# A change to a kernel

A Trainium2 kernel in raw Bass. Each change is traced through the code before it is run; then its result is given, and at the end why.

## The inputs

The reference program's inputs, by name, type and shape:

~~~text
L0_attn_x: float32 [4, 512, 128]
L0_attn_W_in: float32 [128, 128]
L0_attn_b_in: float32 [128]
L0_attn_log_A: float32 [128]
L0_attn_B_vec: float32 [128]
L0_attn_C: float32 [128, 128]
L0_attn_D: float32 [128]
L0_ffn_w_gate: float32 [352, 128]
L0_ffn_w_up: float32 [352, 128]
L0_ffn_w_down: float32 [128, 352]
L1_attn_Wq: float32 [128, 1024]
L1_attn_Wk: float32 [128, 1024]
L1_attn_Wv: float32 [128, 1024]
L1_attn_pre_proj: float32 [16, 16]
L1_attn_post_proj: float32 [16, 16]
L1_attn_mem_k: float32 [16, 16, 64]
L1_attn_mem_v: float32 [16, 16, 64]
L1_attn_Wo: float32 [1024, 128]
L1_attn_bo: float32 [128]
L1_ffn_w12: float32 [8, 256, 128]
L1_ffn_w3: float32 [8, 128, 128]
L1_ffn_shared_w1: float32 [512, 128]
L1_ffn_shared_w2: float32 [512, 128]
L1_ffn_shared_w3: float32 [128, 512]
L1_ffn_router_w: float32 [8, 128]
L1_ffn_expert_bias: float32 [8]
~~~

## The kernel

This version passes the check below. Parts that the changes do not touch are left out, as marked.

~~~python
import concourse.bass as bass
from concourse import mybir
from contextlib import ExitStack
F32 = mybir.dt.float32
I32 = mybir.dt.int32
BF16 = mybir.dt.bfloat16
ALU = mybir.AluOpType
ACT = mybir.ActivationFunctionType
AX = mybir.AxisListType
P = 128
B, T, D = 4, 512, 128
TT = T // P
FI, QB = 352, 16
FCH = [(0, 128), (128, 128), (256, 96)]
H, DH, MEM, TOPK = 16, 64, 16, 64
C = H * DH // P
NE, RH, SH = 8, 128, 4
UNITS = NE + SH
W = MEM + T
NT = [MEM + P * (t + 1) for t in range(TT)]
OFF = [sum(NT[:t]) for t in range(TT)]
STOT = sum(NT)
HEADS = B * H
TURNS = [[(t, 0) for t in range(TT)], [(t, 1) for t in range(1, TT)], [(2, 2), (3, 2), (3, 3)]]
DOWN = 2.0 ** -64
HIDDEN = -2.0 ** -4
LOW = -3e38
REST = 0x7FFFFFFF
WIN = 8
AIM = TOPK - 0.5
GAIN = 0.7
BELOW = -16.0
SAMPLE = (48, 128)
EPS = 1e-5
def mix_jobs():
    return iter(range(10))
def unit(i):
    return divmod(i, UNITS)
def mixed_layers_kernel(nc, xT, W_in, b_in, log_A, B_vec, Cm, Dv, w_gate, w_up, w_down, WqT, WkT, WvT,
                        pre, post, memkT, memvT, Wo, bo, w12T, w3T, s1T, s2T, s3T, rwT, ebias, steer, outT):
    ctx = ExitStack()
    with ctx:
        def sb(name, shape, dt=F32):
            return ctx.enter_context(nc.sbuf_tensor(name, shape, dt))
        def pb(name, cols):
            return ctx.enter_context(nc.psum_tensor(name, [P, cols], F32))
        names = {}
        def sem(name):
            if name not in names:
                names[name] = ctx.enter_context(nc.semaphore(name))
            return names[name]
        ident = sb("ident", [P, P])
# ... lines 53 to 56 left out
        earlier = sb("earlier", [P, NE, NE])
# ... lines 58 to 77 left out
        AT = sb("AT", [P, H, D])
        G = sb("G", [P, H, MEM])
# ... lines 80 to 96 left out
        turned = sb("turned", [P, 7, T])
        hqT = turned[:, 0:6, :].rearrange("p (a k) n -> p a k n", a=2)
        diag = turned[:, 0:B, :]
        Y = [sb(f"Y{i}", [P, W]) for i in range(2)]
        U_st = [turned[:, 3 + i, :].rearrange("p (t d) -> p t d", t=TT) for i in range(2)]
        PT = [turned[:, i, 0:P * len(TURNS[i])] for i in range(3)]
        mem_w = sb("mem_w", [P, TT, H, MEM])
        memT = turned[:, 5:7, :]
        Sx = [sb(f"Sx{i}", [P, TT, W]) for i in range(2)]
        Ex = [sb(f"Ex{i}", [P, TT, W]) for i in range(2)]
# ... lines 107 to 110 left out
        def tiles_of(flat):
            return [flat[:, OFF[t]:OFF[t] + NT[t]] for t in range(TT)]
# ... lines 113 to 116 left out
        cf = [sb(f"cf{i}", [P, 5, TT]) for i in range(2)]
        moved = sb("moved", [P, TT])
        nthr = [[sb(f"nthr{i}_{k}", [P, TT]) for k in range(2)] for i in range(2)]
        signs = [sb(f"signs{i}", [P, TT]) for i in range(2)]
        over = [sb(f"over{i}", [P, TT]) for i in range(2)]
        unread = [sb(f"unread{i}", [P, STOT], BF16) for i in range(2)]
        away = sb("away", [P, TT])
        away2 = sb("away2", [P, TT])
        flips = sb("flips", [P, TT], I32)
# ... lines 126 to 131 left out
        hits = sb("hits", [1, 1 + TT], I32)
# ... lines 133 to 136 left out
        rinv = [sb(f"rinv{i}", [P, TT]) for i in range(2)]
        RT = B * TT
# ... lines 139 to 148 left out
        bA = pb("bA", 512)
        bBC = pb("bBC", 1024)
        bI = pb("bI", 512)
        bE = pb("bE", 512)
# ... lines 153 to 156 left out
        turn_banks = [bF, bG, bI]
        scores_in = [bA[:, 0:NT[0]], bA[:, OFF[1]:OFF[1] + NT[1]], bBC[:, 0:NT[2]], bBC[:, 512 - MEM:1024]]
        hits_in = bA[0:1, 512 - TT * WIN:512]
        octo = quad + [bE[:, :], bF[:, :], bG[:, :], bH[:, :]]
        block = ctx.enter_context(nc.Block())
        mm = nc.tensor.matmul
# ... lines 163 to 178 left out
        LOADED = {k: 16 * len(v) for k, v in loads.items()}
        @block.sync
        def _(sp):
            for b in range(B):
                sp.dma_start(xr[:, b, :], xT[b, :, :]).then_inc(sem(f"x_loaded{b}"), 16)
            for key in ("w_small", "w_qk", "w_fp4", "w_vo", "w_moe"):
                for dst, src in loads[key]:
                    sp.dma_start(dst, src).then_inc(sem(key), 16)
            for b in range(B):
                sp.wait_ge(sem("out_ready"), b + 1)
                sp.dma_start(outT[b, :, :], xc[:, b, :]).then_inc(sem("stored"), 16)
            sp.wait_ge(sem("stored"), 16 * B)
        @block.tensor
        def _(pe):
# ... lines 193 to 211 left out
            def means(q, sequences):
                for b in sequences:
                    if q == 0:
                        pe.wait_ge(sem(f"x_loaded{b}"), 16)
                    elif q < 3:
                        pe.wait_ge(sem("res_ready"), B * (q - 1) + b + 1)
                    else:
                        pe.wait_ge(sem("sum_taken"), b + 1)
                    mm(quad[b], mean_w[:, :], xr[:, b, :], start=True, stop=True).then_inc(sem("ln_mean"), 1)
            def deviations(q):
                for b in range(B):
                    pe.wait_ge(sem("ln_sq"), B * q + b + 1)
                    for t in range(TT):
                        last = mm(quad[b][:, t:t + 1], sq[:, b, t * P:t * P + P], mean_w[:, 0:1], start=True, stop=True)
                    last.then_inc(sem("ln_var"), 1)
                for b in range(B):
                    pe.wait_ge(sem("ln_diag"), B * q + b + 1)
                    mm(quad[b], ones_w[:, :], diag[:, b, :], start=True, stop=True).then_inc(sem("ln_wide"), 1)
# ... lines 230 to 268 left out
            def gate_up(b):
                pe.wait_ge(sem("xqT_copied"), b + 1)
                for t in range(TT):
                    i = TT * b + t
                    if i >= 2:
                        pe.wait_ge(sem("h_tok_done"), i - 1)
                    mm(quad[i % 2][:, 0:FI], sq[:, b, t * P:t * P + P], guT[:, 0, :], start=True, stop=True)
                    mm(quad[2 + i % 2][:, 0:FI], sq[:, b, t * P:t * P + P], guT[:, 1, :], start=True, stop=True).then_inc(sem("gu_done"), 1)
# ... lines 277 to 298 left out
            def keys(g):
                b, h = divmod(g, H)
                if g >= 4:
                    pe.wait_ge(sem("u_copied"), g - 3)
                elif g:
                    pe.wait_ge(sem("y_copied"), g)
                mm(bE[:, :], AT[:, h, :], xn[:, b, :], start=True, stop=True).then_inc(sem("y_done"), 1)
            def projected(g):
                b, h = divmod(g, H)
                pe.wait_ge(sem("y_copied"), min(g + 4, HEADS))
                for jt in range(TT):
                    done = mm(bE[:, jt * P:jt * P + P], xn[:, b, jt * P:jt * P + P], Bw[:, h, :], start=True, stop=True)
                done.then_inc(sem("projected"), 1)
            def scores(g):
                b, h = divmod(g, H)
                k = Y[g % 2]
                pe.wait_ge(sem("g_staged"), g + 1)
                pe.wait_ge(sem("y_copied"), g + 1)
                if g:
                    pe.wait_ge(sem("fetched"), TT * (g - 1) + 2)
                for t in range(TT):
                    x_t = xn[:, b, t * P:t * P + P]
                    if t == 2 and g:
                        pe.wait_ge(sem("fetched"), TT * g)
                    if t < 3:
                        last = mm(scores_in[t], x_t, k[:, 0:NT[t]], start=True, stop=True)
                    else:
                        mm(scores_in[3][:, 0:MEM], x_t, k[:, 0:MEM], start=True, stop=True).then_inc(sem("s_done"), 1)
                        last = mm(scores_in[3][:, MEM:W], x_t, k[:, MEM:W], start=True, stop=True)
                    if t in (1, 3):
                        last.then_inc(sem("s_done"), 1)
            def turn_weights(g):
                for i in (2, 1, 0):
                    pe.wait_ge(sem("normed"), TT * g + (2, 3, 4)[2 - i])
                    for k, (t, jt) in enumerate(TURNS[i]):
                        a = MEM + jt * P
                        last = nc.tensor.transpose(turn_banks[i][:, k * P:k * P + P], Ex[g % 2][:, t, a:a + P], ident[:, :])
                    last.then_inc(sem(f"turned{i}"), 1)
            def values(g):
                b, h = divmod(g, H)
                u = U_st[g % 2]
                pe.wait_ge(sem("u_copied"), g + 1)
                if h == 0 and b:
                    pe.wait_ge(sem("sum_taken"), b)
                for i in (2, 1, 0) if h else (0, 1, 2):
                    pe.wait_ge(sem(f"pt_copied{i}"), g + 1)
                    if i < 2:
                        last = mm(bH[:, i * P:T], u[:, i, :], PT[i], start=h + i == 0, stop=False)
                    else:
                        mm(bH[:, 2 * P:T], u[:, 2, :], PT[2][:, 0:2 * P], start=False, stop=False)
                        last = mm(bH[:, 3 * P:T], u[:, 3, :], PT[2][:, 2 * P:3 * P], start=False, stop=False)
                last.then_inc(sem("pv_done"), 1)
            def found(g):
                pe.wait_ge(sem("pick_ready"), g + 1)
                mm(hits_in, ones_w[:, 0:1], pick[:, :, :], start=True, stop=True).then_inc(sem("hits_ready"), 1)
            def memory_values(b):
                pe.wait_ge(sem("mem_ready"), H * (b + 1))
                for i in range(2):
                    bank = turn_banks[1 + i]
                    for t in range(TT):
                        last = nc.tensor.transpose(bank[:, t * P:t * P + P], mem_w[:, t, 8 * i:8 * i + 8, :], ident[:, :])
                    last.then_inc(sem("memT_done"), 1)
                for i in range(2):
                    pe.wait_ge(sem("memT_copied"), 2 * b + i + 1)
                    last = mm(bH[:, :], Um[:, i, :], memT[:, i, :], start=False, stop=i == 1)
                last.then_inc(sem("att_done"), 1)
            pe.wait_ge(sem("ln_out"), 3 * B)
            for g in range(-4, HEADS + 1):
                if 0 <= g + 2 < HEADS:
                    scores(g + 2)
                if 0 <= g < HEADS:
                    found(g)
                if g == HEADS:
                    pe.wait_ge(sem("fetched"), TT * HEADS)
                    pe.wait_ge(sem("hits_read"), HEADS)
                    means(3, range(B - 1))
                if 0 <= g - 1:
                    turn_weights(g - 1)
                if 0 <= g < HEADS:
                    projected(g)
                if 0 <= g - 1:
                    values(g - 1)
                    if g % H == 0:
                        memory_values(g // H - 1)
                if g + 4 < HEADS:
                    keys(g + 4)
            means(3, (B - 1,))
            deviations(3)
            for b in range(B):
                pe.wait_ge(sem("ln_out"), 3 * B + b + 1)
                for t in range(TT):
                    last = mm(bH[:, (TT * b + t) * NE:(TT * b + t + 1) * NE], xn[:, b, t * P:t * P + P], rw_s[:, :], start=True, stop=True)
            last.then_inc(sem("route_done"), 1)
            def up(i):
                b, u = unit(i)
                if i >= 2:
# ... lines 395 to 403 left out
                mm(quad[i % 2], w1, xn[:, b, :], start=True, stop=True)
                mm(quad[2 + i % 2], w2, xn[:, b, :], start=True, stop=True).then_inc(sem("mo_up"), 1)
                if u == SH - 2:
                    pe.wait_ge(sem("gates_ready"), b + 1)
# ... lines 408 to 423 left out
        def _(act):
            cp = ACT.Copy
            jobs = mix_jobs()
            def mix_copy(k=1):
                for _ in range(k):
                    j = next(jobs)
                    act.wait_ge(sem("mix_done"), j + 1)
                    four = bH[:, :].rearrange("p (h d) -> p h d", h=4)
                    if j < 4:
# ... lines 433 to 440 left out
            def squares(q, sequences):
                for b in sequences:
                    act.wait_ge(sem("ln_xc"), B * q + b + 1)
                    nc.scalar.activation(sq[:, b, :], xc[:, b, :], ACT.Square).then_inc(sem("ln_sq"), 1)
            def diagonals(q):
                for b in range(B):
                    act.wait_ge(sem("ln_inv"), B * q + b + 1)
                    nc.scalar.activation(rstd[:, TT * b:TT * b + TT], rstd[:, TT * b:TT * b + TT], ACT.Sqrt)
                    act.drain()
                    for t in range(TT):
                        last = nc.scalar.activation(diag[:, b, t * P:t * P + P], ident[:, :], cp, scale=rstd[:, TT * b + t:TT * b + t + 1])
                    last.then_inc(sem("ln_diag"), 1)
            act.wait_ge(sem("ident_ready"), 1)
            squares(0, range(B))
            diagonals(0)
            act.wait_ge(sem("w_small"), LOADED["w_small"])
            nc.scalar.activation(negA[:, :], vecs[:, 1:2], ACT.Exp).then_inc(sem("expA"), 1)
            act.wait_ge(sem("bB_ready"), 1)
            for b in range(B):
                act.wait_ge(sem("u_done"), b + 1)
                nc.scalar.activation(sq[:, b, :], quad[b], ACT.Identity, scale=vecs[:, 2:3], bias=bB[:, :]).then_inc(sem("scan_in_ready"), 1)
            mix_copy(3)
            act.wait_ge(sem("w4_turned"), 1)
            for i in range(2):
                nc.scalar.activation(guT[:, i, :], quad[i][:, 0:FI], cp)
# ... lines 466 to 470 left out
            for b in range(B):
                act.wait_ge(sem("xt_done"), b + 1)
                nc.scalar.activation(xc[:, b, :], quad[b], cp).then_inc(sem("x_tok_ready"), 1)
            mix_copy(1)
            for b in range(B):
                act.wait_ge(sem("xqT_done"), b + 1)
                nc.scalar.activation(sq[:, b, :], octo[4 + b % 3], cp).then_inc(sem("xqT_copied"), 1)
                if b < 2:
                    mix_copy(1)
            def silus(b):
                for i in range(TT * b, TT * b + TT):
                    act.wait_ge(sem("gu_done"), i + 1)
                    nc.scalar.activation(hsilu[:, i % 2, :], quad[i % 2][:, 0:FI], ACT.Silu).then_inc(sem("hsilu_ready"), 1)
            silus(0)
            mix_copy(1)
            for b in range(B):
# ... lines 487 to 489 left out
                for k, (o, n) in enumerate(FCH):
                    act.wait_ge(sem("hqT_done"), 3 * b + k + 1)
                    nc.scalar.activation(hqT[0:n, b % 2, k, :], octo[4 + k][0:n, :], cp).then_inc(sem("hqT_copied"), 1)
            squares(2, range(B))
            diagonals(2)
            def key_copy(g):
                act.wait_ge(sem("y_done"), g + 1)
                if g >= 2:
                    act.wait_ge(sem("s_done"), 3 * (g - 1))
                nc.scalar.activation(Y[g % 2][:, MEM:W], bE[:, :], cp).then_inc(sem("y_copied"), 1)
            def tally(g, i):
                if i == 0:
                    act.wait_ge(sem("fetched"), TT * (g + 1))
                act.wait_ge(sem(f"nthr{i}_ready"), g + 1)
                bias = cf[g % 2][:, 0, :] if i == 0 else nthr[g % 2][0][:, :]
                for t in range(TT):
                    last = nc.scalar.activation(unread[0][:, OFF[t]:OFF[t] + NT[t]], Sx[g % 2][:, t, 0:NT[t]], ACT.Sign, bias=bias[:, t:t + 1],
                                                accum_out=signs[i][:, t:t + 1])
                last.then_inc(sem(f"tallied{i}"), 1)
            def count(g):
                act.wait_ge(sem("nthr2_ready"), g + 1)
                for t in range(TT):
                    last = nc.scalar.activation(unread[1][:, OFF[t]:OFF[t] + NT[t]], Sx[g % 2][:, t, 0:NT[t]], ACT.Sign, bias=nthr[g % 2][1][:, t:t + 1],
                                                accum_out=over[g % 2][:, t:t + 1])
                last.then_inc(sem("counted"), 1)
            def weigh(g):
                if g >= 2:
                    act.wait_ge(sem("turned0"), g - 1)
                    act.wait_ge(sem("mem_ready"), g - 1)
                act.wait_ge(sem("nmax_ready"), g + 1)
                for t in range(TT):
                    nc.scalar.activation(Ex[g % 2][:, t, 0:NT[t]], Sx[g % 2][:, t, 0:NT[t]], ACT.Exp,
                                         bias=nmax[g % 2][:, t:t + 1], scale=1 / DOWN).then_inc(sem("exp_done"), 1)
            def turned_copy(g, i):
                act.wait_ge(sem(f"turned{i}"), g + 1)
                if g:
                    act.wait_ge(sem("pv_done"), g)
                nc.scalar.activation(PT[i], turn_banks[i][:, 0:P * len(TURNS[i])], cp).then_inc(sem(f"pt_copied{i}"), 1)
            def memory_copies(b):
                for i in range(2):
                    act.wait_ge(sem("memT_done"), 2 * b + i + 1)
                    nc.scalar.activation(memT[:, i, :], turn_banks[1 + i][:, :], cp).then_inc(sem("memT_copied"), 1)
            for g in range(-3, HEADS + 1):
                if 0 <= g + 1 < HEADS:
                    tally(g + 1, 0)
                if g + 3 < HEADS:
                    key_copy(g + 3)
                if g >= HEADS:
                    squares(3, range(B - 1))
                if 0 <= g - 1:
                    turned_copy(g - 1, 2)
                if 0 <= g + 1 < HEADS:
                    tally(g + 1, 1)
                    weigh(g + 1)
                    count(g + 1)
                if g > 0 and g % H == 0:
                    memory_copies(g // H - 1)
            squares(3, (B - 1,))
            diagonals(3)
            act.wait_ge(sem("route_done"), 1)
            nc.scalar.activation(score[:, :, :], bH[:, 0:RT * NE].rearrange("p (t e) -> p t e", t=RT), ACT.Sigmoid).then_inc(sem("score_ready"), 1)
            for i in range(B * UNITS):
                b, u = unit(i)
                act.wait_ge(sem("mo_up"), i + 1)
                if i >= 2:
                    act.wait_ge(sem("mo_ready"), i - 1)
                nc.scalar.activation(mo_s[:, i % 2, :], quad[i % 2], ACT.Silu).then_inc(sem("mo_silu"), 1)
                if u == SH - 2:
                    act.wait_ge(sem("gT_done"), b + 1)
                    nc.scalar.activation(gT[b % 2][:, :], octo[4][0:3 * NE, :], cp).then_inc(sem("gT_copied"), 1)
        @block.vector
        def _(dve):
            V = nc.vector
# ... lines 563 to 590 left out
            def centre(q, sequences):
                for b in sequences:
                    dve.wait_ge(sem("ln_mean"), B * q + b + 1)
                    V.tensor_tensor(xc[:, b, :], xr[:, b, :], quad[b], ALU.subtract).then_inc(sem("ln_xc"), 1)
            def scale(q):
                for b in range(B):
                    r = rstd[:, TT * b:TT * b + TT]
                    dve.wait_ge(sem("ln_var"), B * q + b + 1)
                    V.tensor_scalar(r, quad[b][:, 0:TT], EPS, None, ALU.add)
                    dve.drain()
                    V.reciprocal(r, r).then_inc(sem("ln_inv"), 1)
                for b in range(B):
                    dve.wait_ge(sem("ln_wide"), B * q + b + 1)
                    V.tensor_tensor(xn[:, b, :], xc[:, b, :], quad[b], ALU.mult).then_inc(sem("ln_out"), 1)
            centre(0, range(B))
            scale(0)
            dve.wait_ge(sem("w_small"), LOADED["w_small"])
            V.tensor_tensor(bB[:, :], vecs[:, 0:1], vecs[:, 2:3], ALU.mult).then_inc(sem("bB_ready"), 1)
            dve.wait_ge(sem("expA"), 1)
            V.tensor_scalar(negA[:, :], negA[:, :], -1.0, None, ALU.mult)
# ... lines 611 to 613 left out
            for b in range(B):
                dve.wait_ge(sem("scan_in_ready"), b + 1)
                V.tensor_tensor_scan(xc[:, b, :], decay[:, :], sq[:, b, :], 0.0, ALU.mult, ALU.add).then_inc(sem("scan_done"), 1)
                V.scalar_tensor_tensor(xr[:, b, :], xn[:, b, :], vecs[:, 3:4], xr[:, b, :], ALU.mult, ALU.add)
            dve.wait_ge(sem("w_fp4"), LOADED["w_fp4"])
# ... lines 619 to 624 left out
            for b in range(B):
                dve.wait_ge(sem("y_ssm"), b + 1)
                V.tensor_tensor(xr[:, b, :], xr[:, b, :], octo[4 + b % 3], ALU.add).then_inc(sem("res_ready"), 1)
            centre(1, range(B))
            scale(1)
# ... lines 630 to 633 left out
            def down_add(b):
                dve.wait_ge(sem("down_done"), b + 1)
                V.tensor_tensor(xr[:, b, :], xr[:, b, :], bE[:, :], ALU.add).then_inc(sem("res_ready"), 1)
            for b in range(B):
                for t in range(TT):
                    i = TT * b + t
                    dve.wait_ge(sem("hsilu_ready"), i + 1)
                    V.tensor_tensor(h_tok[b][:, t, :], hsilu[:, i % 2, :], quad[2 + i % 2][:, 0:FI], ALU.mult).then_inc(sem("h_tok_done"), 1)
                dve.drain()
                quantise(h_tok[b].rearrange("p t f -> p (t f)"), TT * FI).then_inc(sem("hq_ready"), 1)
# ... lines 644 to 649 left out
            dve.wait_ge(sem("w_moe"), LOADED["w_moe"])
            dve.wait_ge(sem("masks_ready"), 1)
            def fetch(g):
                for t in range(TT):
                    if t != 1:
                        dve.wait_ge(sem("s_done"), 3 * g + (1, 0, 2, 3)[t])
                    V.tensor_tensor_reduce(out=Sx[g % 2][:, t, 0:NT[t]], in0=scores_in[t], in1=causal[:, W - NT[t]:W], scale=DOWN, scalar=LOW,
                                           op0=ALU.add, op1=ALU.max, accum_out=rmax[g % 2][:, t:t + 1]).then_inc(sem("fetched"), 1)
            def measure(g):
                x = Sx[g % 2]
                dve.wait_ge(sem("fetched"), TT * g + 1)
                V.tensor_reduce(size[g % 2][:, 0:1], x[:, 0, MEM:MEM + SAMPLE[0]], AX.X, ALU.add, apply_absolute_value=True)
                dve.wait_ge(sem("fetched"), TT * g + 4)
                V.tensor_reduce(size[g % 2][:, 1:TT], x[:, 1:TT, MEM:MEM + SAMPLE[1]], AX.X, ALU.add,
                                apply_absolute_value=True).then_inc(sem("sized"), 1)
            def flip(g):
                dve.wait_ge(sem("counted"), g + 1)
                V.tensor_tensor(away[:, :], over[g % 2][:, :], steer_s[:, 5, :], ALU.add).then_inc(sem("away_ready"), 1)
                dve.wait_ge(sem("away_ready"), g + 1)
                V.tensor_scalar(flips[:, :], away[:, :].bitcast(I32), REST, None, ALU.bitwise_or).then_inc(sem("flips_ready"), 1)
                dve.wait_ge(sem("flips_ready"), g + 1)
                for t in (3, 2, 1, 0):
                    dve.wait_ge(sem("y_ready"), TT * g + 4 - t)
                    V.tensor_scalar(near[t].bitcast(I32), y[g % 2][t].bitcast(I32), flips[:, t:t + 1], None, ALU.bitwise_xor).then_inc(sem("flipped"), 1)
            def nearest(g, tiles):
                for t in tiles:
                    dve.wait_ge(sem("flipped"), TT * g + 4 - t)
                    last = V.max(top[:, t, :], near[t])
                last.then_inc(sem("topped"), 1)
            def read_hits(g):
                dve.wait_ge(sem("hits_ready"), g + 1)
                with nc.allow_low_precision(reason="whole numbers up to 512"):
                    V.tensor_reduce(hits[:, 0:1], hits_in, AX.X, ALU.add).then_inc(sem("hits_read"), 1)
            def turned_copy(g, i):
                dve.wait_ge(sem(f"turned{i}"), g + 1)
                if g:
                    dve.wait_ge(sem("pv_done"), g)
                V.tensor_copy(PT[i], turn_banks[i][:, 0:P * len(TURNS[i])]).then_inc(sem(f"pt_copied{i}"), 1)
            def value_copy(g):
                dve.wait_ge(sem("projected"), g + 1)
                if g >= 2:
                    dve.wait_ge(sem("pv_done"), g - 1)
                V.tensor_copy(U_st[g % 2], bE[:, :].rearrange("p (t d) -> p t d", t=TT)).then_inc(sem("u_copied"), 1)
            def redo_missed(g):
                dve.wait_ge(sem("hits_read"), g + 1)
                with dve.If(dve.value_load(hits[0:1, 0:1]) < TT * P):
                    with nc.allow_low_precision(reason="whole numbers up to 128"):
                        V.tensor_reduce(hits[:, 1:1 + TT], hits_in.rearrange("p (t k) -> p t k", t=TT), AX.X, ALU.add)
                    for t in range(TT):
                        V.tensor_copy(near[t], y[g % 2][t])
                    dve.drain()
                    per_tile = [dve.value_load(hits[0:1, 1 + t:2 + t]) for t in range(TT)]
                    with dve.Fori(0, TOPK // WIN):
                        for t in range(TT):
                            with dve.If(per_tile[t] < P):
                                V.max(top_all[:, :], near[t])
                                dve.drain()
                                V.tensor_copy(yk[:, t:t + 1], top_all[:, WIN - 1:WIN])
                                V.match_replace(near[t], top_all[:, :], near[t], LOW)
                                dve.drain()
            def keep(g):
                for t in range(TT):
                    dve.wait_ge(sem("exp_done"), TT * g + t + 1)
                    V.scalar_tensor_tensor(Ex[g % 2][:, t, 0:NT[t]], y[g % 2][t], yk[:, t:t + 1], Ex[g % 2][:, t, 0:NT[t]],
                                           ALU.is_ge, ALU.mult, accum_out=rsum[:, t:t + 1]).then_inc(sem("kept"), 1)
                dve.wait_ge(sem("kept"), TT * (g + 1))
                V.reciprocal(rinv[g % 2][:, :], rsum[:, :]).then_inc(sem("p_ready"), 1)
            def take_sum(b):
                dve.wait_ge(sem("att_done"), b + 1)
                V.scalar_tensor_tensor(xr[:, b, :], bH[:, :], vecs[:, 4:5], xr[:, b, :], ALU.add, ALU.add).then_inc(sem("sum_taken"), 1)
            def select(g):
                flip(g)
                nearest(g, (3, 2))
                nearest(g, (1, 0))
                read_hits(g)
                dve.wait_ge(sem("topped"), 2 * g + 2)
                V.tensor_tensor(picked_top[:, :, :], pick[:, :, :], top[:, :, :], ALU.mult).then_inc(sem("top_picked"), 1)
                if g:
                    turned_copy(g - 1, 1)
                dve.wait_ge(sem("top_picked"), g + 1)
                V.tensor_reduce(vk[:, :], picked_top[:, :, :], AX.X, ALU.add).then_inc(sem("vk_ready"), 1)
                if g:
                    turned_copy(g - 1, 0)
                dve.wait_ge(sem("vk_ready"), g + 1)
                V.tensor_tensor(yk[:, :].bitcast(I32), vk[:, :].bitcast(I32), flips[:, :], ALU.bitwise_xor).then_inc(sem("yk_ready"), 1)
                redo_missed(g)
                dve.wait_ge(sem("yk_ready"), g + 1)
                keep(g)
            for g in range(-2, HEADS + 1):
                if 0 <= g < HEADS:
                    select(g)
                if g + 2 < HEADS:
                    fetch(g + 2)
                    measure(g + 2)
                if 0 <= g < HEADS:
                    value_copy(g)
                if g > H and g % H == 1:
                    take_sum(g // H - 1)
            turned_copy(HEADS - 1, 1)
            turned_copy(HEADS - 1, 0)
            centre(3, range(B - 1))
            take_sum(B - 1)
            centre(3, (B - 1,))
# ... lines 753 to 780 left out
            def add_out(b):
                dve.wait_ge(sem("mo_down"), UNITS * (b + 1))
                V.tensor_tensor(xc[:, b, :], xr[:, b, :], octo[6 + b % 2], ALU.add).then_inc(sem("out_ready"), 1)
            for i in range(B * UNITS):
                b, u = unit(i)
# ... lines 786 to 804 left out
        def _(pool):
# ... lines 806 to 821 left out
            Gp.tensor_copy(ident_h[:, :], ident[:, :])
            pool.drain().then_inc(sem("masks_ready"), 1)
            for j in mix_jobs():
                if j == 0:
                    for key in ("w_qk", "w_vo"):
                        pool.wait_ge(sem(key), LOADED[key])
                for c in range(C):
                    if j:
                        pool.wait_ge(sem("mix_used"), C * (j - 1) + c + 1)
                    if j < 8:
                        w, m = ((wq_s, pre_s), (wo_s, post_s))[j // 4]
# ... lines 833 to 839 left out
                    last.then_inc(sem("mix_ready"), 1)
            pool.wait_ge(sem("mix_copied"), 10)
            def stage_memory_keys(g):
                if g >= 2:
                    pool.wait_ge(sem("s_done"), 3 * (g - 1))
                Gp.tensor_copy(Y[g % 2][:, 0:MEM], G[:, g % H, :]).then_inc(sem("g_staged"), 1)
            def first_threshold(g):
                ph = g % 2
                pool.wait_ge(sem("sized"), g + 1)
                if g >= 2:
                    pool.wait_ge(sem("counted"), g - 1)
                Gp.tensor_tensor(cf[ph][:, :, :], size[ph][:, :].unsqueeze(1).broadcast_to((P, 5, TT)), steer_s[:, 0:5, :],
                                 ALU.mult).then_inc(sem("nthr0_ready"), 1)
                Gp.tensor_scalar(nmax[ph][:, :], rmax[ph][:, :], -1 / DOWN, None, ALU.mult).then_inc(sem("nmax_ready"), 1)
            def move(g, i):
                ph = g % 2
                pool.wait_ge(sem(f"tallied{i}"), g + 1)
                Gp.tensor_tensor(moved[:, :], signs[i][:, :], cf[ph][:, 2 + i, :], ALU.mult)
                if i == 0:
                    pool.drain()
                    Gp.tensor_tensor(nthr[ph][0][:, :], moved[:, :], cf[ph][:, 1, :], ALU.add).then_inc(sem("nthr1_ready"), 1)
                    pool.drain()
                    Gp.tensor_tensor(cf[ph][:, 4, :], nthr[ph][0][:, :], cf[ph][:, 4, :], ALU.add)
                else:
                    pool.drain()
                    Gp.tensor_tensor(nthr[ph][1][:, :], moved[:, :], cf[ph][:, 4, :], ALU.add)
                    pool.drain().then_inc(sem("nthr2_ready"), 1)
            def shift(g):
                ph = g % 2
                if g >= 2:
                    pool.wait_ge(sem("kept"), TT * (g - 1))
                for t in (3, 2, 1, 0):
                    Gp.tensor_scalar(y[ph][t], Sx[ph][:, t, 0:NT[t]], nthr[ph][1][:, t:t + 1], None, ALU.add).then_inc(sem("y_ready"), 1)
            def pick_last(g):
                pool.wait_ge(sem("away_ready"), g + 1)
                Gp.tensor_tensor(away2[:, :], away[:, :], away[:, :], ALU.mult)
                pool.drain()
                Gp.tensor_tensor(pick[:, :, :], odd2[:, :].unsqueeze(1).broadcast_to((P, TT, WIN)),
                                 away2[:, :].unsqueeze(2).broadcast_to((P, TT, WIN)), ALU.subtract)
                pool.drain()
                Gp.tensor_scalar(pick[:, :, :], pick[:, :, :], 0.0, None, ALU.is_equal).then_inc(sem("pick_ready"), 1)
            def norm(g):
                b, h = divmod(g, H)
                e, r = Ex[g % 2], rinv[g % 2]
                pool.wait_ge(sem("p_ready"), g + 1)
                for t in (3, 2, 1, 0):
                    Gp.tensor_tensor(e[:, t, MEM:NT[t]], e[:, t, MEM:NT[t]], r[:, t:t + 1].broadcast_to((P, NT[t] - MEM)), ALU.mult).then_inc(sem("normed"), 1)
                if h == 0 and b:
                    pool.wait_ge(sem("memT_done"), 2 * b)
                Gp.tensor_tensor(mem_w[:, :, h, :], e[:, :, 0:MEM], r[:, :].unsqueeze(2).broadcast_to((P, TT, MEM)), ALU.mult).then_inc(sem("mem_ready"), 1)
            pool.wait_ge(sem("ln_out"), 3 * B)
            for g in range(-3, HEADS):
                if g >= 0:
                    pick_last(g)
                if 0 <= g + 1 < HEADS:
                    move(g + 1, 0)
                if g + 3 < HEADS:
                    stage_memory_keys(g + 3)
                if 0 <= g + 1 < HEADS:
                    move(g + 1, 1)
                    shift(g + 1)
                if 0 <= g + 2 < HEADS:
                    first_threshold(g + 2)
                if g >= 0:
                    norm(g)
def steering():
    from math import erfc, exp, pi, sqrt
    import numpy as np
    out = np.zeros((P, 6, TT), np.float32)
    for t in range(TT):
        for p in range(P):
            n = MEM + P * t + p + 1
            sigma = sqrt(pi / 2) / SAMPLE[min(t, 1)]
            out[p, 5, t] = NT[t] - 2 * min(n, TOPK) + 1
            if n <= TOPK:
                hidden = -HIDDEN * (SAMPLE[0] - 1 - p)
                out[p, 0:2, t] = -HIDDEN / 2 / hidden if hidden else -BELOW * sigma
                continue
            lo, hi = -8.0, 8.0
            for _ in range(60):
                z = (lo + hi) / 2
                lo, hi = (z, hi) if n * erfc(z / sqrt(2)) / 2 > AIM else (lo, z)
            slope = n * exp(-z * z / 2) / sqrt(2 * pi)
            step = sigma / slope / 2
            shift = NT[t] - 2 * AIM
            out[p, 0:5, t] = -z * sigma, -z * sigma - shift * step, -step, -GAIN * step, -GAIN * step * shift
    return out
def kernel(**inputs):
    import numpy as np
    import concourse.bacc as bacc
    from concourse.bass_utils import run_bass_kernel_spmd
    a = {k: np.asarray(v) for k, v in inputs.items()}
    def col(x):
        return x.reshape(-1, 1)
    def chunked(w):
        return w.reshape(-1, P, w.shape[1]).transpose(1, 0, 2)
    def by_half(w):
        return w.reshape(C, 2, H).transpose(1, 0, 2)
    def mem(m):
        return m.transpose(0, 2, 1).reshape(C, P, MEM).transpose(1, 0, 2)
    arrays = {
        "xT": a["L0_attn_x"].transpose(0, 2, 1), "W_in": a["L0_attn_W_in"], "b_in": col(a["L0_attn_b_in"]),
        "log_A": col(a["L0_attn_log_A"]), "B_vec": col(a["L0_attn_B_vec"]), "C": a["L0_attn_C"], "D": col(a["L0_attn_D"]),
        "w_gate": a["L0_ffn_w_gate"], "w_up": a["L0_ffn_w_up"], "w_down": a["L0_ffn_w_down"],
        "WqT": chunked(a["L1_attn_Wq"].T), "WkT": chunked(a["L1_attn_Wk"].T), "WvT": chunked(a["L1_attn_Wv"].T),
        "pre": by_half(a["L1_attn_pre_proj"]), "post": by_half(a["L1_attn_post_proj"].T),
        "memkT": mem(a["L1_attn_mem_k"]), "memvT": mem(a["L1_attn_mem_v"]), "Wo": chunked(a["L1_attn_Wo"]), "bo": col(a["L1_attn_bo"]),
        "w12T": a["L1_ffn_w12"].transpose(2, 0, 1), "w3T": a["L1_ffn_w3"].transpose(2, 0, 1),
        "s1T": a["L1_ffn_shared_w1"].T, "s2T": a["L1_ffn_shared_w2"].T, "s3T": chunked(a["L1_ffn_shared_w3"].T),
        "rwT": a["L1_ffn_router_w"].T, "ebias": a["L1_ffn_expert_bias"].reshape(1, NE),
        "steer": steering(),
    }
    nc = bacc.Bacc("TRN2", target_bir_lowering=False, num_devices=1)
    feeds, args = {}, []
    for name, v in arrays.items():
        v = np.ascontiguousarray(v)
        feeds[f"in_{name}"] = v
        args.append(nc.dram_tensor(f"in_{name}", v.shape, mybir.dt.from_np(v.dtype), kind="ExternalInput").ap())
    args.append(nc.dram_tensor("outT", (B, D, T), F32, kind="ExternalOutput").ap())
    mixed_layers_kernel(nc, *args)
    r = run_bass_kernel_spmd(nc, [feeds], core_ids=[0])
    return np.ascontiguousarray(r.results[0]["outT"].transpose(0, 2, 1))
~~~

## The check

Each version is built for the chip and then run in the instruction-level simulator with its race detector on. The run must end, and the outputs must be finite and agree with the reference within bounds. A version can fail by a data race, a semaphore race, a deadlock, NaN or inf, wrong values, a read of memory that it has not written, or a refusal by the build. The simulator fills memory that was never written with NaN and refuses most reads of bytes that still belong to an earlier tile.

## Change 1, to the kernel above

~~~diff
--- before.py
+++ after.py
@@ -117,9 +117,11 @@
         cf = [sb(f"cf{i}", [P, 5, TT]) for i in range(2)]
         moved = sb("moved", [P, TT])
         nthr = [[sb(f"nthr{i}_{k}", [P, TT]) for k in range(2)] for i in range(2)]
-        signs = [sb(f"signs{i}", [P, TT]) for i in range(2)]
+        spread = sb("spread", [P, TT, P])
+        above = sb("above", [P, TT])
+        signs = sb("signs", [P, TT])
         over = [sb(f"over{i}", [P, TT]) for i in range(2)]
-        unread = [sb(f"unread{i}", [P, STOT], BF16) for i in range(2)]
+        unread = [sb(f"unread{i}", [P, STOT], BF16) for i in range(3)]
         away = sb("away", [P, TT])
         away2 = sb("away2", [P, TT])
         flips = sb("flips", [P, TT], I32)
@@ -328,11 +330,11 @@
                     if t in (1, 3):
                         last.then_inc(sem("s_done"), 1)
             def turn_weights(g):
+                pe.wait_ge(sem("spread_ready"), g + 1)
                 for i in (2, 1, 0):
-                    pe.wait_ge(sem("normed"), TT * g + (2, 3, 4)[2 - i])
                     for k, (t, jt) in enumerate(TURNS[i]):
                         a = MEM + jt * P
-                        last = nc.tensor.transpose(turn_banks[i][:, k * P:k * P + P], Ex[g % 2][:, t, a:a + P], ident[:, :])
+                        last = mm(turn_banks[i][:, k * P:k * P + P], Ex[g % 2][:, t, a:a + P], spread[:, t, :], start=True, stop=True)
                     last.then_inc(sem(f"turned{i}"), 1)
             def values(g):
                 b, h = divmod(g, H)
@@ -364,10 +366,6 @@
                 last.then_inc(sem("att_done"), 1)
             pe.wait_ge(sem("ln_out"), 3 * B)
             for g in range(-4, HEADS + 1):
-                if 0 <= g + 2 < HEADS:
-                    scores(g + 2)
-                if 0 <= g < HEADS:
-                    found(g)
                 if g == HEADS:
                     pe.wait_ge(sem("fetched"), TT * HEADS)
                     pe.wait_ge(sem("hits_read"), HEADS)
@@ -375,13 +373,16 @@
                 if 0 <= g - 1:
                     turn_weights(g - 1)
                 if 0 <= g < HEADS:
+                    found(g)
                     projected(g)
                 if 0 <= g - 1:
                     values(g - 1)
-                    if g % H == 0:
-                        memory_values(g // H - 1)
+                if 0 <= g + 3 < HEADS:
+                    scores(g + 3)
                 if g + 4 < HEADS:
                     keys(g + 4)
+                if g and g % H == 0:
+                    memory_values(g // H - 1)
             means(3, (B - 1,))
             deviations(3)
             for b in range(B):
@@ -497,19 +498,17 @@
                 if g >= 2:
                     act.wait_ge(sem("s_done"), 3 * (g - 1))
                 nc.scalar.activation(Y[g % 2][:, MEM:W], bE[:, :], cp).then_inc(sem("y_copied"), 1)
-            def tally(g, i):
-                if i == 0:
-                    act.wait_ge(sem("fetched"), TT * (g + 1))
-                act.wait_ge(sem(f"nthr{i}_ready"), g + 1)
-                bias = cf[g % 2][:, 0, :] if i == 0 else nthr[g % 2][0][:, :]
-                for t in range(TT):
-                    last = nc.scalar.activation(unread[0][:, OFF[t]:OFF[t] + NT[t]], Sx[g % 2][:, t, 0:NT[t]], ACT.Sign, bias=bias[:, t:t + 1],
-                                                accum_out=signs[i][:, t:t + 1])
-                last.then_inc(sem(f"tallied{i}"), 1)
+            def tally(g):
+                act.wait_ge(sem("fetched"), TT * (g + 1))
+                act.wait_ge(sem("nthr1_ready"), g + 1)
+                for t in range(TT):
+                    last = nc.scalar.activation(unread[0][:, OFF[t]:OFF[t] + NT[t]], Sx[g % 2][:, t, 0:NT[t]], ACT.Sign, bias=nthr[g % 2][0][:, t:t + 1],
+                                                accum_out=signs[:, t:t + 1])
+                last.then_inc(sem("tallied"), 1)
             def count(g):
                 act.wait_ge(sem("nthr2_ready"), g + 1)
                 for t in range(TT):
-                    last = nc.scalar.activation(unread[1][:, OFF[t]:OFF[t] + NT[t]], Sx[g % 2][:, t, 0:NT[t]], ACT.Sign, bias=nthr[g % 2][1][:, t:t + 1],
+                    last = nc.scalar.activation(unread[2][:, OFF[t]:OFF[t] + NT[t]], Sx[g % 2][:, t, 0:NT[t]], ACT.Sign, bias=nthr[g % 2][1][:, t:t + 1],
                                                 accum_out=over[g % 2][:, t:t + 1])
                 last.then_inc(sem("counted"), 1)
             def weigh(g):
@@ -525,22 +524,30 @@
                 if g:
                     act.wait_ge(sem("pv_done"), g)
                 nc.scalar.activation(PT[i], turn_banks[i][:, 0:P * len(TURNS[i])], cp).then_inc(sem(f"pt_copied{i}"), 1)
+            def value_copy(g):
+                act.wait_ge(sem("projected"), g + 1)
+                if g >= 2:
+                    act.wait_ge(sem("pv_done"), g - 1)
+                nc.scalar.activation(U_st[g % 2], bE[:, :].rearrange("p (t d) -> p t d", t=TT), cp).then_inc(sem("u_copied"), 1)
             def memory_copies(b):
                 for i in range(2):
                     act.wait_ge(sem("memT_done"), 2 * b + i + 1)
                     nc.scalar.activation(memT[:, i, :], turn_banks[1 + i][:, :], cp).then_inc(sem("memT_copied"), 1)
             for g in range(-3, HEADS + 1):
-                if 0 <= g + 1 < HEADS:
-                    tally(g + 1, 0)
                 if g + 3 < HEADS:
                     key_copy(g + 3)
+                if 0 <= g + 1 < HEADS:
+                    tally(g + 1)
                 if g >= HEADS:
                     squares(3, range(B - 1))
                 if 0 <= g - 1:
-                    turned_copy(g - 1, 2)
+                    for i in (2, 1, 0):
+                        turned_copy(g - 1, i)
                 if 0 <= g + 1 < HEADS:
-                    tally(g + 1, 1)
                     weigh(g + 1)
+                if 0 <= g < HEADS:
+                    value_copy(g)
+                if 0 <= g + 1 < HEADS:
                     count(g + 1)
                 if g > 0 and g % H == 0:
                     memory_copies(g // H - 1)
@@ -650,6 +657,9 @@
             dve.wait_ge(sem("w_moe"), LOADED["w_moe"])
             dve.wait_ge(sem("masks_ready"), 1)
             def fetch(g):
+                if g >= 2:
+                    dve.wait_ge(sem("exp_done"), TT * (g - 1))
+                    dve.wait_ge(sem("counted"), g - 1)
                 for t in range(TT):
                     if t != 1:
                         dve.wait_ge(sem("s_done"), 3 * g + (1, 0, 2, 3)[t])
@@ -662,6 +672,12 @@
                 dve.wait_ge(sem("fetched"), TT * g + 4)
                 V.tensor_reduce(size[g % 2][:, 1:TT], x[:, 1:TT, MEM:MEM + SAMPLE[1]], AX.X, ALU.add,
                                 apply_absolute_value=True).then_inc(sem("sized"), 1)
+            def tally(g):
+                dve.wait_ge(sem("thr0_ready"), g + 1)
+                for t in range(TT):
+                    last = V.tensor_scalar(unread[1][:, OFF[t]:OFF[t] + NT[t]], Sx[g % 2][:, t, 0:NT[t]], cf[g % 2][:, 0, t:t + 1], 0.0, ALU.is_ge, ALU.add,
+                                           accum_out=above[:, t:t + 1])
+                last.then_inc(sem("tallied0"), 1)
             def flip(g):
                 dve.wait_ge(sem("counted"), g + 1)
                 V.tensor_tensor(away[:, :], over[g % 2][:, :], steer_s[:, 5, :], ALU.add).then_inc(sem("away_ready"), 1)
@@ -678,27 +694,19 @@
                 last.then_inc(sem("topped"), 1)
             def read_hits(g):
                 dve.wait_ge(sem("hits_ready"), g + 1)
+                with nc.allow_low_precision(reason="whole numbers up to 128"):
+                    V.tensor_reduce(hits[:, 0:TT], hits_in.rearrange("p (t k) -> p t k", t=TT), AX.X, ALU.add).then_inc(sem("hits_read"), 1)
+            def add_hits(g):
+                dve.wait_ge(sem("hits_read"), g + 1)
                 with nc.allow_low_precision(reason="whole numbers up to 512"):
-                    V.tensor_reduce(hits[:, 0:1], hits_in, AX.X, ALU.add).then_inc(sem("hits_read"), 1)
-            def turned_copy(g, i):
-                dve.wait_ge(sem(f"turned{i}"), g + 1)
-                if g:
-                    dve.wait_ge(sem("pv_done"), g)
-                V.tensor_copy(PT[i], turn_banks[i][:, 0:P * len(TURNS[i])]).then_inc(sem(f"pt_copied{i}"), 1)
-            def value_copy(g):
-                dve.wait_ge(sem("projected"), g + 1)
-                if g >= 2:
-                    dve.wait_ge(sem("pv_done"), g - 1)
-                V.tensor_copy(U_st[g % 2], bE[:, :].rearrange("p (t d) -> p t d", t=TT)).then_inc(sem("u_copied"), 1)
+                    V.tensor_reduce(hits[:, TT:TT + 1], hits[:, 0:TT], AX.X, ALU.add).then_inc(sem("hits_added"), 1)
             def redo_missed(g):
-                dve.wait_ge(sem("hits_read"), g + 1)
-                with dve.If(dve.value_load(hits[0:1, 0:1]) < TT * P):
-                    with nc.allow_low_precision(reason="whole numbers up to 128"):
-                        V.tensor_reduce(hits[:, 1:1 + TT], hits_in.rearrange("p (t k) -> p t k", t=TT), AX.X, ALU.add)
+                dve.wait_ge(sem("hits_added"), g + 1)
+                with dve.If(dve.value_load(hits[0:1, TT:TT + 1]) < TT * P):
                     for t in range(TT):
                         V.tensor_copy(near[t], y[g % 2][t])
                     dve.drain()
-                    per_tile = [dve.value_load(hits[0:1, 1 + t:2 + t]) for t in range(TT)]
+                    per_tile = [dve.value_load(hits[0:1, t:t + 1]) for t in range(TT)]
                     with dve.Fori(0, TOPK // WIN):
                         for t in range(TT):
                             with dve.If(per_tile[t] < P):
@@ -717,36 +725,32 @@
             def take_sum(b):
                 dve.wait_ge(sem("att_done"), b + 1)
                 V.scalar_tensor_tensor(xr[:, b, :], bH[:, :], vecs[:, 4:5], xr[:, b, :], ALU.add, ALU.add).then_inc(sem("sum_taken"), 1)
-            def select(g):
-                flip(g)
-                nearest(g, (3, 2))
-                nearest(g, (1, 0))
-                read_hits(g)
+            def weights(g):
                 dve.wait_ge(sem("topped"), 2 * g + 2)
                 V.tensor_tensor(picked_top[:, :, :], pick[:, :, :], top[:, :, :], ALU.mult).then_inc(sem("top_picked"), 1)
-                if g:
-                    turned_copy(g - 1, 1)
+                add_hits(g)
                 dve.wait_ge(sem("top_picked"), g + 1)
                 V.tensor_reduce(vk[:, :], picked_top[:, :, :], AX.X, ALU.add).then_inc(sem("vk_ready"), 1)
-                if g:
-                    turned_copy(g - 1, 0)
                 dve.wait_ge(sem("vk_ready"), g + 1)
                 V.tensor_tensor(yk[:, :].bitcast(I32), vk[:, :].bitcast(I32), flips[:, :], ALU.bitwise_xor).then_inc(sem("yk_ready"), 1)
                 redo_missed(g)
                 dve.wait_ge(sem("yk_ready"), g + 1)
                 keep(g)
-            for g in range(-2, HEADS + 1):
-                if 0 <= g < HEADS:
-                    select(g)
+            for g in range(-2, HEADS):
+                if g > H and g % H == 1:
+                    take_sum(g // H - 1)
+                if 0 <= g:
+                    flip(g)
+                    nearest(g, (3, 2))
+                    nearest(g, (1, 0))
+                    read_hits(g)
                 if g + 2 < HEADS:
                     fetch(g + 2)
                     measure(g + 2)
-                if 0 <= g < HEADS:
-                    value_copy(g)
-                if g > H and g % H == 1:
-                    take_sum(g // H - 1)
-            turned_copy(HEADS - 1, 1)
-            turned_copy(HEADS - 1, 0)
+                if 0 <= g:
+                    weights(g)
+                if g + 2 < HEADS:
+                    tally(g + 2)
             centre(3, range(B - 1))
             take_sum(B - 1)
             centre(3, (B - 1,))
@@ -849,21 +853,23 @@
                 if g >= 2:
                     pool.wait_ge(sem("counted"), g - 1)
                 Gp.tensor_tensor(cf[ph][:, :, :], size[ph][:, :].unsqueeze(1).broadcast_to((P, 5, TT)), steer_s[:, 0:5, :],
-                                 ALU.mult).then_inc(sem("nthr0_ready"), 1)
+                                 ALU.mult).then_inc(sem("thr0_ready"), 1)
                 Gp.tensor_scalar(nmax[ph][:, :], rmax[ph][:, :], -1 / DOWN, None, ALU.mult).then_inc(sem("nmax_ready"), 1)
-            def move(g, i):
+            def second_threshold(g):
                 ph = g % 2
-                pool.wait_ge(sem(f"tallied{i}"), g + 1)
-                Gp.tensor_tensor(moved[:, :], signs[i][:, :], cf[ph][:, 2 + i, :], ALU.mult)
-                if i == 0:
-                    pool.drain()
-                    Gp.tensor_tensor(nthr[ph][0][:, :], moved[:, :], cf[ph][:, 1, :], ALU.add).then_inc(sem("nthr1_ready"), 1)
-                    pool.drain()
-                    Gp.tensor_tensor(cf[ph][:, 4, :], nthr[ph][0][:, :], cf[ph][:, 4, :], ALU.add)
-                else:
-                    pool.drain()
-                    Gp.tensor_tensor(nthr[ph][1][:, :], moved[:, :], cf[ph][:, 4, :], ALU.add)
-                    pool.drain().then_inc(sem("nthr2_ready"), 1)
+                pool.wait_ge(sem("tallied0"), g + 1)
+                Gp.tensor_tensor(moved[:, :], above[:, :], cf[ph][:, 2, :], ALU.mult)
+                pool.drain()
+                Gp.tensor_tensor(nthr[ph][0][:, :], moved[:, :], cf[ph][:, 1, :], ALU.add).then_inc(sem("nthr1_ready"), 1)
+                pool.drain()
+                Gp.tensor_tensor(cf[ph][:, 4, :], nthr[ph][0][:, :], cf[ph][:, 4, :], ALU.add)
+            def third_threshold(g):
+                ph = g % 2
+                pool.wait_ge(sem("tallied"), g + 1)
+                Gp.tensor_tensor(moved[:, :], signs[:, :], cf[ph][:, 3, :], ALU.mult)
+                pool.drain()
+                Gp.tensor_tensor(nthr[ph][1][:, :], moved[:, :], cf[ph][:, 4, :], ALU.add)
+                pool.drain().then_inc(sem("nthr2_ready"), 1)
             def shift(g):
                 ph = g % 2
                 if g >= 2:
@@ -878,30 +884,32 @@
                                  away2[:, :].unsqueeze(2).broadcast_to((P, TT, WIN)), ALU.subtract)
                 pool.drain()
                 Gp.tensor_scalar(pick[:, :, :], pick[:, :, :], 0.0, None, ALU.is_equal).then_inc(sem("pick_ready"), 1)
-            def norm(g):
+            def spread_scale(g):
                 b, h = divmod(g, H)
-                e, r = Ex[g % 2], rinv[g % 2]
+                r = rinv[g % 2]
                 pool.wait_ge(sem("p_ready"), g + 1)
-                for t in (3, 2, 1, 0):
-                    Gp.tensor_tensor(e[:, t, MEM:NT[t]], e[:, t, MEM:NT[t]], r[:, t:t + 1].broadcast_to((P, NT[t] - MEM)), ALU.mult).then_inc(sem("normed"), 1)
+                if g:
+                    pool.wait_ge(sem("turned0"), g)
+                Gp.tensor_tensor(spread[:, :, :], ident[:, :].unsqueeze(1).broadcast_to((P, TT, P)),
+                                 r[:, :].unsqueeze(2).broadcast_to((P, TT, P)), ALU.mult).then_inc(sem("spread_ready"), 1)
                 if h == 0 and b:
                     pool.wait_ge(sem("memT_done"), 2 * b)
-                Gp.tensor_tensor(mem_w[:, :, h, :], e[:, :, 0:MEM], r[:, :].unsqueeze(2).broadcast_to((P, TT, MEM)), ALU.mult).then_inc(sem("mem_ready"), 1)
+                Gp.tensor_tensor(mem_w[:, :, h, :], Ex[g % 2][:, :, 0:MEM], r[:, :].unsqueeze(2).broadcast_to((P, TT, MEM)), ALU.mult).then_inc(sem("mem_ready"), 1)
             pool.wait_ge(sem("ln_out"), 3 * B)
             for g in range(-3, HEADS):
+                if 0 <= g + 1 < HEADS:
+                    second_threshold(g + 1)
                 if g >= 0:
                     pick_last(g)
-                if 0 <= g + 1 < HEADS:
-                    move(g + 1, 0)
                 if g + 3 < HEADS:
                     stage_memory_keys(g + 3)
                 if 0 <= g + 1 < HEADS:
-                    move(g + 1, 1)
+                    third_threshold(g + 1)
                     shift(g + 1)
                 if 0 <= g + 2 < HEADS:
                     first_threshold(g + 2)
                 if g >= 0:
-                    norm(g)
+                    spread_scale(g)
 def steering():
     from math import erfc, exp, pi, sqrt
     import numpy as np
@@ -913,16 +921,17 @@
             out[p, 5, t] = NT[t] - 2 * min(n, TOPK) + 1
             if n <= TOPK:
                 hidden = -HIDDEN * (SAMPLE[0] - 1 - p)
-                out[p, 0:2, t] = -HIDDEN / 2 / hidden if hidden else -BELOW * sigma
+                out[p, 1, t] = -HIDDEN / 2 / hidden if hidden else -BELOW * sigma
+                out[p, 0, t] = -out[p, 1, t]
                 continue
             lo, hi = -8.0, 8.0
             for _ in range(60):
                 z = (lo + hi) / 2
                 lo, hi = (z, hi) if n * erfc(z / sqrt(2)) / 2 > AIM else (lo, z)
             slope = n * exp(-z * z / 2) / sqrt(2 * pi)
-            step = sigma / slope / 2
-            shift = NT[t] - 2 * AIM
-            out[p, 0:5, t] = -z * sigma, -z * sigma - shift * step, -step, -GAIN * step, -GAIN * step * shift
+            step = sigma / slope
+            half = GAIN * step / 2
+            out[p, 0:5, t] = z * sigma, AIM * step - z * sigma, -step, -half, half * (2 * AIM - NT[t])
     return out
 def kernel(**inputs):
     import numpy as np
~~~

### Trace

1. Hunks in order.
- SBUF: new `spread` [P,4,128], `above`; one `signs`; a third `unread`.
- `turn_weights`: waits `spread_ready`; matmul against `spread` replaces the transpose (bF, bG, bI).
- PE loop: `found(g)` after `turn_weights(g-1)`; `scores(g+3)` late in the trip; `memory_values` last.
- ACT `tally(g)`: one pass, `nthr1_ready`, `tallied`; `count` writes `unread[2]`.
- ACT gains `value_copy` (bE, `U_st`, `u_copied`) and all three `turned_copy`.
- DVE `fetch`: waits `exp_done`, `counted`.
- DVE `tally`: `thr0_ready`, `unread[1]`, `above`, `tallied0`.
- `read_hits`, `add_hits`, `redo_missed`: new `hits` layout, `hits_added`.
- DVE loop: `weights(g)` after `fetch(g+2)`; `take_sum` first.
- Pool: `second_threshold`, `third_threshold`, `spread_scale`; `normed` gone.
- `steering`: rows 0 to 4.

2. Does the steady loop have a cycle? Subscripts are trip numbers.
- PE_g: turn(g-1), found(g), projected(g), values(g-1), scores(g+3), keys(g+4).
- ACT_g: key_copy(g+3), tally(g+1), turned_copy(g-1), weigh(g+1), value_copy(g), count(g+1).
- DVE_g: flip, nearest, read_hits(g), fetch and measure(g+2), weights(g), tally(g+2).
- Pool_g: second(g+1), pick_last(g), stage(g+3), third and shift(g+1), first(g+2), spread_scale(g).

turn(g-1) needs Pool_{g-1}, which needs `p_ready` from DVE_{g-1}. found(g) needs pick_last(g), which follows flip(g), which needs count(g) from ACT_{g-1}. read_hits(g) needs found(g). fetch(g+2) needs scores(g+2) from PE_{g-1}, and `exp_done` ≥ 4(g+1) and `counted` ≥ g+1 from ACT_{g-1}. scores(g+3) needs `fetched` ≥ 4(g+2)+2 and 4(g+3), both from fetch(g+2) in DVE_g. ACT's tally(g+1) needs second(g+1), which needs `tallied0` ≥ g+2 from DVE_{g-1}. keys(g+4) needs `u_copied` ≥ g+1 from ACT_g, whose value_copy needs projected(g) and values(g-2), both earlier on PE. Every edge points backwards.

3. First trips. PE_-4: keys(0). PE_-3: scores(0) needs stage(0) (Pool_-3) and key_copy(0) (ACT_-3); keys(1) needs `y_copied` 1. PE_-2: scores(1) needs `fetched` 2 and 4 from DVE_-2. DVE_-2's tally(0) needs first(0) in Pool_-2, which needs `sized` 1, already issued. ACT_-1: key_copy(2) needs `s_done` 3; tally(0) needs second(0). PE_0: projected(0) needs `y_copied` 4 from ACT_0's first call. All these waits are met.

4. Batch boundary: the condition is `if g and g % H == 0`. Only -4 to -1 are negative, with `% 16` giving 12 to 15, so it fires at 16, 32, 48, 64. memory_values(0) needs `mem_ready` 16 (Pool_15) and `memT_copied` (end of ACT_16). values(16) in PE_17 needs `sum_taken` 1, raised at the head of DVE_17 after `att_done` 1 from PE_16. Pool_16 waits `memT_done` ≥ 2 before rewriting `mem_w`. The bank reuse: the memory transposes into bG and bI follow values(15), which waited every `pt_copied`; turn(16) follows the `memT_copied` waits. Ordered both ways.

5. Last trip. PE_64 waits `fetched` 256 (fetch(63), DVE_61) and `hits_read` 64 (DVE_63), then means(3), turn(63), values(63). ACT_64 runs squares(3, 0..2), which need centre(3) after the DVE loop, then turned_copy(63). take_sum runs at g = 17, 33, 49 and once after the loop: four in all. The counts match.

6. Bank bA holds scores t=0 (columns 0 to 143), t=1 (144 to 415) and `hits_in` (480 to 511, partition 0). The Trainium skill, "PSUM — Partial Sum Buffer", states that a TensorE write and a VectorE read in one bank and quadrant collide even at disjoint columns.
- found(g) against fetch(g+1)'s read: found waits `pick_ready`, behind flip(g). fetch(g+1) finished before, because measure(g+1) waits `fetched` ≥ 4(g+1)+4 on DVE.
- found(g) against fetch(g+2): read_hits(g) waits `hits_ready` g+1 before fetch(g+2) is issued.
- scores(g+3) against read_hits(g): scores waits `fetched` ≥ 4(g+2)+2, raised by later DVE instructions. In the old order, the same kind of edge ran select(g) then fetch(g+2) then scores(g+3). `hits_read` rides on read_hits itself, and the same page calls the VectorE queue strict FIFO, so the read precedes fetch's increments.
- found(g+1) against add_hits: add_hits reads only SBUF, and `redo_missed` no longer reads `hits_in`, though it now runs after fetch.

No conflict in bA.

7. Does fetch(g+2) overwrite `Sx[g%2]` too early? The readers of head g, `measure(g)` apart:
- weigh and count: closed by `exp_done` and `counted`.
- ACT tally: before count via `nthr2_ready`.
- shift(g): flip(g) waited `y_ready`.
- DVE tally(g): completed before second(g), which is upstream of `counted`.

`rmax[g%2]` is read into `nmax` before weigh(g). `size[g%2]` is read before `thr0_ready`. weights(g) reads `y`, `Ex`, `top`, `pick`, `flips`, none of which fetch or measure writes.

8. Small buffers.
- `above`: tally(g+2) writes it; second(g+1) read it upstream of `nthr1_ready`. tally(g+2) waits `thr0_ready` g+3 from first(g+2), after second(g+1) and its drains on Pool.
- `signs`: tally(g+1) waits second(g+1), issued after third(g) and its drain.
- `pick`: pick_last(g+1) waits `away_ready` g+2, from flip(g+1), after weights(g), where `top_picked` was waited. found(g) was seen via `hits_ready`.
- `spread`: written before its first read through `spread_ready`; rewritten only after `turned0` ≥ g, the last matmul group of turn(g-1).
- `rinv[g%2]`: keep(g+2) waits `exp_done` from weigh(g+2), which waits `mem_ready` g+1.
- `hits`: read_hits(g+1) follows the sequencer loads of head g.
- `cf[ph]`: first(g+2) waits `counted` g+1.

Each has its closing line.

9. bE now has only ACT as reader in the loop. projected(g) waits `y_copied` min(g+4,64), and keys(g+4) waits `u_copied` g+1. For g = 61 to 63 there is no keys between. projected(61) waits only `y_copied` 64; does it overwrite bE while value_copy(60) reads? PE_60 ends with values(59) and scores(63), neither waiting `u_copied` 61. PE_61 first runs turn(60) and found(61). found(61) waits `pick_ready` 62, behind flip(61), which waits `counted` 62. count(61) is issued in ACT_60 right after value_copy(60), and the ScalarE queue is strict FIFO. That chain closes it. For projected(63): `counted` 64 comes from count(63) in ACT_62, after value_copy(62). The order rests on that queue order, not on a `u_copied` wait.

10. Values. The matmul gives out[j,q] = Σ_p Ex[p,j]·δ(p,q)·r[p], which is the transpose times rinv, and `mem_w` is scaled separately. Thresholds: old nthr0 = size·(-zσ - shift·s - s·signs) with s = σ/slope/2 and signs = 2·above - NT. This equals -zσ + 2s·(AIM - above), and the new form is AIM·step - zσ - step·above with step = 2s. They match. Row 3 is -half = -GAIN·s, and row 4 is half·(2·AIM - NT) = -GAIN·s·shift. Row 0 is negated because `is_ge` compares against a threshold where Sign added a bias. For n ≤ 64, row 2 is zero.

11. Legality and space. `spread` adds 2048 bytes. `unread` adds STOT = 144+272+400+528 = 1344 × 2 = 2688 bytes; `above` balances one `signs`. That is about 4.7 KiB, and the total cannot be formed because allocations are left out. DVE `tensor_scalar` has an fp32 pointer scalar, a 0/1 bf16 output and an fp32 accumulator with add, seed 0.0. `add_hits` reduces int32 values below 2^24 inside `allow_low_precision`. Pool touches no PSUM. The Trainium skill does not say how the builder treats op1 with `accum_out`; either reading with add and 0.0 gives the count.

12. Forecast. No cycle, unwritten read or arithmetic mismatch appears. The riskiest new access is projected(61..63) overwriting bE after ACT's value_copy, closed by `pe.wait_ge(sem("pick_ready"), g + 1)` through `counted`. Remaining risks, in order met: SBUF space at build, then the detector not crediting that queue-order chain. The expectation is a pass.

Verdict before the run: it passes the check (chance of passing: 66 in 100).

### Result

The version passed the check. It also gave the right result on a Trainium2 chip.

## Why change 1 passed

A near version failed with a data race:

~~~text
PsumBankConflict: PSUM bank conflict (core 0): DVE READ(bA) and the earlier PE WRITE(bA) both use PSUM bank 0, partitions 0-31, and nothing orders them: the earlier instruction is PE instruction #321 and engine DVE is only synchronized with PE instructions through #316.
Prior Instruction I-638 :  PE Matmult wait:S[pick_ready]>=1 out=[dt.float32@bA_set+480:[[512, 1], [1, 32]]] in=[dt.float32@pick_set:[[32, 128], [1, 32]], dt.float32@ones_w_set:[[128, 128], [1, 1]]] start_tensor_calc=True stop_tensor_calc=True tile_size=(128, 32) tile_position=(0, 0)  update:S[hits_ready]++1
[cut]
~~~

From that version to this one:

~~~diff
--- before.py
+++ after.py
@@ -695,15 +695,17 @@
             def read_hits(g):
                 dve.wait_ge(sem("hits_ready"), g + 1)
+                with nc.allow_low_precision(reason="whole numbers up to 128"):
+                    V.tensor_reduce(hits[:, 0:TT], hits_in.rearrange("p (t k) -> p t k", t=TT), AX.X, ALU.add).then_inc(sem("hits_read"), 1)
+            def add_hits(g):
+                dve.wait_ge(sem("hits_read"), g + 1)
                 with nc.allow_low_precision(reason="whole numbers up to 512"):
-                    V.tensor_reduce(hits[:, 0:1], hits_in, AX.X, ALU.add).then_inc(sem("hits_read"), 1)
+                    V.tensor_reduce(hits[:, TT:TT + 1], hits[:, 0:TT], AX.X, ALU.add).then_inc(sem("hits_added"), 1)
             def redo_missed(g):
-                dve.wait_ge(sem("hits_read"), g + 1)
-                with dve.If(dve.value_load(hits[0:1, 0:1]) < TT * P):
-                    with nc.allow_low_precision(reason="whole numbers up to 128"):
-                        V.tensor_reduce(hits[:, 1:1 + TT], hits_in.rearrange("p (t k) -> p t k", t=TT), AX.X, ALU.add)
+                dve.wait_ge(sem("hits_added"), g + 1)
+                with dve.If(dve.value_load(hits[0:1, TT:TT + 1]) < TT * P):
                     for t in range(TT):
                         V.tensor_copy(near[t], y[g % 2][t])
                     dve.drain()
-                    per_tile = [dve.value_load(hits[0:1, 1 + t:2 + t]) for t in range(TT)]
+                    per_tile = [dve.value_load(hits[0:1, t:t + 1]) for t in range(TT)]
                     with dve.Fori(0, TOPK // WIN):
                         for t in range(TT):
@@ -725,7 +727,7 @@
                 V.scalar_tensor_tensor(xr[:, b, :], bH[:, :], vecs[:, 4:5], xr[:, b, :], ALU.add, ALU.add).then_inc(sem("sum_taken"), 1)
             def weights(g):
-                read_hits(g)
                 dve.wait_ge(sem("topped"), 2 * g + 2)
                 V.tensor_tensor(picked_top[:, :, :], pick[:, :, :], top[:, :, :], ALU.mult).then_inc(sem("top_picked"), 1)
+                add_hits(g)
                 dve.wait_ge(sem("top_picked"), g + 1)
                 V.tensor_reduce(vk[:, :], picked_top[:, :, :], AX.X, ALU.add).then_inc(sem("vk_ready"), 1)
@@ -742,4 +744,5 @@
                     nearest(g, (3, 2))
                     nearest(g, (1, 0))
+                    read_hits(g)
                 if g + 2 < HEADS:
                     fetch(g + 2)
~~~

The weak place is bank bA. It holds `scores_in[0]` and `scores_in[1]` (columns 0 to 415) and `hits_in` (columns 480 to 511, partition 0). The Trainium skill, "PSUM — Partial Sum Buffer", states the rule: two engines in one bank and 32-partition quadrant collide even on disjoint columns.

This change issues `scores(g + 3)` late in a PE trip, and `found(0)` still follows `scores(2)`, as in the old order. The `s_done` waits in `fetch(2)` therefore say nothing about `found(0)`. The order comes from `read_hits(g)` standing before `fetch(g + 2)`: its `dve.wait_ge(sem("hits_ready"), g + 1)` waits for that matmul. The original kernel had the same protection, with `read_hits(g)` inside `select(g)`.

The near version called `read_hits(g)` inside `weights(g)`, after the fetch. Its message names I-638, `wait:S[pick_ready]>=1`, writing `bA_set+480`, which is `found(0)`. DVE was synchronized with PE only through #316, and the write is #321. The DVE read is cut from the message, but the code fixes it as `fetch(2)`: every other DVE read of bA ends before `found(0)` or stands behind the `hits_ready` wait. The count agrees: `found(0)` is the fifth matmul after the t = 1 matmul of `scores(2)`, which raises the `s_done` value that `fetch(2)` waits for before it reads bA.

The message shown does not report the reverse hazard. Of the semaphores that DVE raises, `scores(g + 3)` waits only on `fetched`, so a later read of `hits_in` would have nothing ordering it. Here `read_hits` takes the per-tile sums early, and `add_hits` and `redo_missed` read only SBUF.

The trace in hindsight. Step 6 decided it: "read_hits(g) waits `hits_ready` g+1 before fetch(g+2) is issued" is the edge the near version lacked. One figure is off: the 2048 + 2688 = 4736 bytes of step 11 are 4.6 KiB, not 4.7.

Step 12 ranked `projected(61..63)` on bE as riskiest, while the near run failed on bA. The bE chain through `counted` and `pick_ready` holds as traced.

Step 11 rested on left-out allocations for space and on a guess about op1 with `accum_out`. The build settles the space and accepts that call; the right values agree with the guess but do not settle it. The pass also shows that the detector accepted the queue-order edges of steps 6 and 9 on this run. For the chip, those edges rest on the strict FIFO statement and the one correct result.

To carry over. When matmuls or PSUM reads are reordered around a bank that holds several regions, check for each reader that a wait on its own queue covers the latest PE write anywhere in that bank and quadrant, not only the write of its own columns. Check the same for each later write against every remaining read, conditional ones included.
